# Selective-scan pipeline: finer PSUM pieces for the turned dB·u tile, and a new place for the y summation in the TensorE order

A Trainium2 kernel in raw Bass, reviewed for correctness before it was run.

## The reference

~~~python
import numpy as np
import jax
import jax.numpy as jnp
def _softmax(x, axis=-1):
    return jax.nn.softmax(x, axis=axis)
def _gelu(x):
    return jax.nn.gelu(x, approximate=True)
def _silu(x):
    return jax.nn.silu(x)
def _sigmoid(x):
    return jax.nn.sigmoid(x)
def _layernorm(x, axis=-1, eps=1e-05):
    m = jnp.mean(x, axis=axis, keepdims=True)
    v = jnp.var(x, axis=axis, keepdims=True)
    return (x - m) / jnp.sqrt(v + eps)
def _scatter_add(tgt, idx, src, axis=0):
    return tgt.at[idx].add(src)
def _segment_sum(src, seg, n):
    return jax.ops.segment_sum(src, seg, n)
kernel_name = 'mk_audio_tower_d1_tok_audfeat1024_r4_100dc5'
def setup_inputs(seed: int=0):
    np.random.seed(seed)
    _w = jnp.asarray
    def _rec_inputs():
        import jax
        import jax.numpy as jnp
        _rk = jax.random.key(seed)
        x = 0.00021031 + 1.00007 * jax.random.normal(jax.random.fold_in(_rk, 1), (32, 750, 256), jnp.float32)
        return x
    x = _rec_inputs()
    def _L0_tok_setup():
        import jax, jax.numpy as jnp
        import numpy as np
        DIM = 256
        SEGMENT_SIZE = 256
        DILATION_RATE = 2
        key = jax.random.key(seed)
        x = jax.random.normal(key, (4, 2048, DIM), dtype=jnp.float32)
        return {'x': x}
    _L0_tok_all = _L0_tok_setup()
    _L0_tok_in = {k: v for k, v in _L0_tok_all.items() if k in ()}
    del _L0_tok_all
    def _L0_attn_setup():
        import jax, jax.numpy as jnp
        import numpy as np
        from jax import lax
        D_MODEL = 256
        D_STATE = 16
        D_CONV = 4
        D_INNER = 2 * D_MODEL
        def _selective_scan(u, dt, A, Bm, Cm):
            dA = jnp.exp(jnp.einsum('bld,dn->bldn', dt, A))
            dB = jnp.einsum('bld,bln->bldn', dt, Bm)
            batch, L, D = u.shape
            N = A.shape[1]
            h0 = jnp.zeros((batch, D, N), dtype=u.dtype)
            def step(h, inp):
                dA_i, dB_i, u_i, C_i = inp
                h = dA_i * h + dB_i * u_i[:, :, None]
                y = jnp.einsum('bdn,bn->bd', h, C_i)
                return (h, y)
            xs = (jnp.moveaxis(dA, 1, 0), jnp.moveaxis(dB, 1, 0), jnp.moveaxis(u, 1, 0), jnp.moveaxis(Cm, 1, 0))
            _, ys = lax.scan(step, h0, xs)
            return jnp.moveaxis(ys, 0, 1)
        key = jax.random.key(seed)
        ks = jax.random.split(key, 8)
        s = 0.02
        x = jax.random.normal(ks[0], (2, 256, D_MODEL), dtype=jnp.float32)
        W_in = jax.random.normal(ks[1], (2 * D_INNER, D_MODEL), dtype=jnp.float32) * s
        W_conv = jax.random.normal(ks[2], (D_INNER, 1, D_CONV), dtype=jnp.float32) * s
        b_conv = jnp.zeros((D_INNER,), dtype=jnp.float32)
        W_dt = jax.random.normal(ks[3], (D_INNER, D_INNER), dtype=jnp.float32) * s
        b_dt = jnp.zeros((D_INNER,), dtype=jnp.float32)
        W_B = jax.random.normal(ks[4], (D_STATE, D_INNER), dtype=jnp.float32) * s
        W_C = jax.random.normal(ks[5], (D_STATE, D_INNER), dtype=jnp.float32) * s
        A_log = jnp.log(jnp.tile(jnp.arange(1, D_STATE + 1, dtype=jnp.float32), (D_INNER, 1)))
        W_out = jax.random.normal(ks[6], (D_MODEL, D_INNER), dtype=jnp.float32) * s
        return {'x': x, 'W_in': W_in, 'W_conv': W_conv, 'b_conv': b_conv, 'W_dt': W_dt, 'b_dt': b_dt, 'W_B': W_B, 'W_C': W_C, 'A_log': A_log, 'W_out': W_out}
    _L0_attn_all = _L0_attn_setup()
    _L0_attn_in = {k: v for k, v in _L0_attn_all.items() if k in ('W_in', 'W_conv', 'b_conv', 'W_dt', 'b_dt', 'W_B', 'W_C', 'A_log', 'W_out')}
    del _L0_attn_all
    def _L0_ffn_setup():
        import jax, jax.numpy as jnp
        import numpy as np
        B, S, H, I = (2, 512, 256, 128)
        E, K, G, TG = (64, 8, 8, 4)
        SCALE = 2.5
        CAP = 256
        key = jax.random.key(seed)
        ks = jax.random.split(key, 6)
        hidden_states = jax.random.normal(ks[0], (B, S, H), jnp.float32)
        gate_w = jax.random.normal(ks[1], (E, H), jnp.float32) * 0.02
        gate_bias = jax.random.normal(ks[2], (E,), jnp.float32) * 0.02
        w_gate = jax.random.normal(ks[3], (E, H, I), jnp.float32) * (1.0 / np.sqrt(H))
        w_up = jax.random.normal(ks[4], (E, H, I), jnp.float32) * (1.0 / np.sqrt(H))
        w_down = jax.random.normal(ks[5], (E, I, H), jnp.float32) * (1.0 / np.sqrt(I))
        return {'hidden_states': hidden_states, 'gate_w': gate_w, 'gate_bias': gate_bias, 'w_gate': w_gate, 'w_up': w_up, 'w_down': w_down}
    _L0_ffn_all = _L0_ffn_setup()
    _L0_ffn_in = {k: v for k, v in _L0_ffn_all.items() if k in ('gate_w', 'gate_bias', 'w_gate', 'w_up', 'w_down')}
    del _L0_ffn_all
    return {'x': x, 'L0_attn_W_in': _L0_attn_in['W_in'], 'L0_attn_W_conv': _L0_attn_in['W_conv'], 'L0_attn_b_conv': _L0_attn_in['b_conv'], 'L0_attn_W_dt': _L0_attn_in['W_dt'], 'L0_attn_b_dt': _L0_attn_in['b_dt'], 'L0_attn_W_B': _L0_attn_in['W_B'], 'L0_attn_W_C': _L0_attn_in['W_C'], 'L0_attn_A_log': _L0_attn_in['A_log'], 'L0_attn_W_out': _L0_attn_in['W_out'], 'L0_ffn_gate_w': _L0_ffn_in['gate_w'], 'L0_ffn_gate_bias': _L0_ffn_in['gate_bias'], 'L0_ffn_w_gate': _L0_ffn_in['w_gate'], 'L0_ffn_w_up': _L0_ffn_in['w_up'], 'L0_ffn_w_down': _L0_ffn_in['w_down']}
def reference(x, L0_attn_W_in, L0_attn_W_conv, L0_attn_b_conv, L0_attn_W_dt, L0_attn_b_dt, L0_attn_W_B, L0_attn_W_C, L0_attn_A_log, L0_attn_W_out, L0_ffn_gate_w, L0_ffn_gate_bias, L0_ffn_w_gate, L0_ffn_w_up, L0_ffn_w_down):
    import jax
    import jax.numpy as jnp
    def _L0_tok_ref(x):
        import jax, jax.numpy as jnp
        import numpy as np
        DIM = 256
        SEGMENT_SIZE = 256
        DILATION_RATE = 2
        B, S, D = x.shape
        pad = -S % SEGMENT_SIZE
        x = jnp.pad(x, ((0, 0), (0, pad), (0, 0)))
        x = x.reshape(B, -1, SEGMENT_SIZE, D)
        x = x[:, :, ::DILATION_RATE, :]
        q = k = v = x
        scale = 1.0 / jnp.sqrt(jnp.asarray(D, dtype=x.dtype))
        scores = jnp.einsum('bsqd,bskd->bsqk', q, k) * scale
        probs = jax.nn.softmax(scores, axis=-1)
        attn = jnp.einsum('bsqk,bskd->bsqd', probs, v)
        return attn.reshape(B, -1, D)
    def _L0_attn_ref(x, W_in, W_conv, b_conv, W_dt, b_dt, W_B, W_C, A_log, W_out):
        import jax, jax.numpy as jnp
        import numpy as np
        from jax import lax
        D_MODEL = 256
        D_STATE = 16
        D_CONV = 4
        D_INNER = 2 * D_MODEL
        def _selective_scan(u, dt, A, Bm, Cm):
            dA = jnp.exp(jnp.einsum('bld,dn->bldn', dt, A))
            dB = jnp.einsum('bld,bln->bldn', dt, Bm)
            batch, L, D = u.shape
            N = A.shape[1]
            h0 = jnp.zeros((batch, D, N), dtype=u.dtype)
            def step(h, inp):
                dA_i, dB_i, u_i, C_i = inp
                h = dA_i * h + dB_i * u_i[:, :, None]
                y = jnp.einsum('bdn,bn->bd', h, C_i)
                return (h, y)
            xs = (jnp.moveaxis(dA, 1, 0), jnp.moveaxis(dB, 1, 0), jnp.moveaxis(u, 1, 0), jnp.moveaxis(Cm, 1, 0))
            _, ys = lax.scan(step, h0, xs)
            return jnp.moveaxis(ys, 0, 1)
        batch, L, _ = x.shape
        xz = x @ W_in.T
        x_in, z = jnp.split(xz, 2, axis=-1)
        xc = jnp.moveaxis(x_in, 1, 2)
        xc = lax.conv_general_dilated(xc, W_conv, (1,), [(D_CONV - 1, 0)], dimension_numbers=('NCH', 'OIH', 'NCH'), feature_group_count=D_INNER)
        xc = xc + b_conv[None, :, None]
        xc = jax.nn.silu(xc)
        x_conv = jnp.moveaxis(xc, 1, 2)
        dt = jax.nn.softplus(x_conv @ W_dt.T + b_dt)
        Bm = x_conv @ W_B.T
        Cm = x_conv @ W_C.T
        A = -jnp.exp(A_log)
        y = _selective_scan(x_conv, dt, A, Bm, Cm)
        out = y * jax.nn.silu(z)
        return out @ W_out.T
    def _L0_ffn_ref(hidden_states, gate_w, gate_bias, w_gate, w_up, w_down):
        import jax, jax.numpy as jnp
        import numpy as np
        B, S, H, I = (2, 512, 256, 128)
        E, K, G, TG = (64, 8, 8, 4)
        SCALE = 2.5
        CAP = 256
        b, s, h = hidden_states.shape
        x = hidden_states.reshape(-1, h)
        n = x.shape[0]
        logits = x.astype(jnp.float32) @ gate_w.astype(jnp.float32).T
        scores = jax.nn.sigmoid(logits)
        sfc = scores + gate_bias[None, :]
        group_scores = jax.lax.top_k(sfc.reshape(n, G, E // G), 2)[0].sum(-1)
        gidx = jax.lax.top_k(group_scores, TG)[1]
        gmask = jnp.zeros((n, G), bool).at[jnp.arange(n)[:, None], gidx].set(True)
        smask = jnp.repeat(gmask, E // G, axis=1)
        tmp = jnp.where(smask, sfc, -jnp.inf)
        topk_idx = jax.lax.top_k(tmp, K)[1]
        topk_w = jnp.take_along_axis(scores, topk_idx, axis=1)
        topk_w = topk_w / (topk_w.sum(-1, keepdims=True) + 1e-20)
        topk_w = topk_w * SCALE
        e = topk_idx.reshape(-1)
        token = jnp.repeat(jnp.arange(n), K)
        oh = jax.nn.one_hot(e, E, dtype=jnp.int32)
        pos = jnp.take_along_axis(jnp.cumsum(oh, 0) - 1, e[:, None], 1)[:, 0]
        valid = pos < CAP
        pos_c = jnp.where(valid, pos, CAP)
        buf = jnp.zeros((E, CAP + 1, h), x.dtype).at[e, pos_c].set(x[token])[:, :CAP]
        g = jnp.einsum('ech,ehi->eci', buf, w_gate)
        u = jnp.einsum('ech,ehi->eci', buf, w_up)
        y = jnp.einsum('eci,eih->ech', jax.nn.silu(g) * u, w_down)
        y_slots = y[e, jnp.minimum(pos, CAP - 1)]
        w_slot = topk_w.reshape(-1) * valid.astype(topk_w.dtype)
        out = jnp.zeros((n, h), jnp.float32).at[token].add(y_slots * w_slot[:, None])
        return out.reshape(b, s, h)
    h = _L0_tok_ref(x)
    h = h + _L0_attn_ref(_layernorm(h, axis=-1), L0_attn_W_in, L0_attn_W_conv, L0_attn_b_conv, L0_attn_W_dt, L0_attn_b_dt, L0_attn_W_B, L0_attn_W_C, L0_attn_A_log, L0_attn_W_out)
    h = h + _L0_ffn_ref(_layernorm(h, axis=-1), L0_ffn_gate_w, L0_ffn_gate_bias, L0_ffn_w_gate, L0_ffn_w_up, L0_ffn_w_down)
    return h
_drawn_inputs = setup_inputs
def setup_inputs(seed=0):
    import zlib
    import numpy as np
    out = dict(_drawn_inputs(seed))
    spreads = {'L0_attn_b_conv': (0.0, 0.8), 'L0_attn_b_dt': (0.0, 0.8)}
    factors = {'L0_attn_W_in': 8.0,
     'L0_attn_W_conv': 8.0,
     'L0_attn_W_dt': 8.0,
     'L0_attn_W_B': 8.0,
     'L0_attn_W_C': 8.0,
     'L0_attn_A_log': 8.0,
     'L0_attn_W_out': 8.0,
     'L0_ffn_gate_w': 8.0,
     'L0_ffn_gate_bias': 8.0,
     'L0_ffn_w_gate': 8.0,
     'L0_ffn_w_up': 8.0,
     'L0_ffn_w_down': 8.0}
    for name, (base, spread) in spreads.items():
        noise = np.random.default_rng([zlib.crc32(name.encode()), seed]).standard_normal(out[name].shape)
        drawn = base * np.exp(spread * noise) if base else spread * noise
        out[name] = jnp.asarray(drawn.astype(out[name].dtype))
    for name, factor in factors.items():
        out[name] = (out[name] * factor).astype(out[name].dtype)
    return out
~~~

## The kernel before

This version passed the check below.

Parts that the change does not touch are left out, as marked.

~~~python
from contextlib import ExitStack
import concourse.bass as bass
from concourse import mybir
F32 = mybir.dt.float32
BF16 = mybir.dt.bfloat16
U32 = mybir.dt.uint32
I32 = mybir.dt.int32
ALU = mybir.AluOpType
ACT = mybir.ActivationFunctionType
AX = mybir.AxisListType
P = 128
D = 256
SEG = 256
DIL = 2
NSEG = 3
L = NSEG * P
DI = 512
CH = DI // P
KD = D // P
NS = 16
GN = 4
NG = NS // GN
PIECES = ((0, 1), (1, 3))
PB = len(PIECES)
CG = 4
TAPS = 4
NE = 64
EPS = 1e-5
G = 8
GE = NE // G
SLOTS = 256
TOPG = 4
TOPK = 8
SCALE = 2.5
FAR = -3.0e38
TAKEN = -3.2e38
ABSENT = 3.2e38
ROUTE_STEPS = 14
def after(eng, sem, count):
    if isinstance(count, int) and count <= 0:
        return
    eng.wait_ge(sem, count)
POOL_PART = (3, 11, 12, 15,)
DIAG = (9,)
SCALED = NS - len(DIAG)
def scaled_before(k):
    return k - sum(d < k for d in DIAG)
SLOTTED = (("X2T0", "XN1", "X0", "X2", "Z0", "Z2", "D0", "D2", "CB", "YT0", "BT", "PT", "AT0", "DU1", "O0"),
           ("XN0", "X2T1", "X1", "X3", "Z1", "LG", "S", "D1", "D3", "YT1", "YT2", "DU0", "AT1", "DU2", "O1"))
LAG = {**dict.fromkeys(("S", "PT", "AT0", "AT1",), 2),
       **dict.fromkeys(("XN0", "XN1", "X0", "X1", "X2", "X3", "Z0", "Z1", "Z2", "D0", "D1", "D2", "D3", "CB", "BT", "DU0",
                           "DU1", "DU2",), 1),
       **dict.fromkeys(("YT0", "YT1", "YT2", "O0", "O1",), -1),
       **dict.fromkeys(("X2T0", "X2T1", "LG",), -3)}
def sequence_phase(nc, x, w, bc_dram, h_out, x_tab, ch_tab):
    NB, S, _ = x.shape
    TAIL = (S - (NSEG - 1) * SEG + DIL - 1) // DIL
    with ExitStack() as ctx:
        def sb(name, shape, dt=F32):
            return ctx.enter_context(nc.sbuf_tensor(name, shape, dt))
        def ps(name, shape):
            return ctx.enter_context(nc.psum_tensor(name, shape, F32))
        def sem(name):
            return ctx.enter_context(nc.semaphore(name))
        w_in = sb("w_in", [P, KD, 2 * DI])
        w_dt = sb("w_dt", [P, CH, DI])
        w_bc = sb("w_bc", [P, CH, 2 * NS])
        w_out = sb("w_out", [P, CH, D])
        w_gt = sb("w_gt", [P, KD, NE])
        w_cv = sb("w_cv", [P, CH, TAPS])
        b_cv = sb("b_cv", [P, CH])
        b_dt = sb("b_dt", [P, CH])
        a_neg = sb("a_neg", [P, CH, NS])
        ident = sb("ident", [P, P])
        xs = sb("xs", [P, NSEG, D])
        xt = sb("xt", [P, KD, L])
        h1 = sb("h1", [P, NSEG, D])
        h2 = sb("h2", [P, NSEG, D])
        turned = sb("turned", [P, KD, L])
        turned2 = sb("turned2", [P, KD, L])
        normed1 = sb("normed1", [P, NSEG, D])
        normed2 = sb("normed2", [P, NSEG, D])
        probs_of = normed1[:, :, :].rearrange("p s d -> p (s d)").rearrange("p (j s k) -> p j s k", j=2, s=NSEG)
        prob, prob_t = probs_of[:, 0, :, :], probs_of[:, 1, :, :]
        dt = [sb(f"dt{q}", [P, CH, L]) for q in range(2)]
        zs_t = [sb(f"zs_t{q}", [P, NSEG, DI]) for q in range(2)]
        dtu_t = [sb(f"dtu_t{q}", [P, NSEG, DI]) for q in range(2)]
        dbu_t = [sb(f"dbu_t{q}", [P, NSEG, DI]) for q in range(2)]
        b_t = [sb(f"b_t{q}", [P, NSEG, NS]) for q in range(2)]
        xin = sb("xin", [P, CH, TAPS - 1 + L])
        u = sb("u", [P, CH, L])
        soft = sb("soft", [P, CH, L])
        yz_t = sb("yz_t", [P, NSEG, DI])
        yz = sb("yz", [P, CH, L])
        bc_rows = sb("bc_rows", [P, L])
        c_all = sb("c_all", [P, NS, L])
        diag = sb("diag", [P, len(DIAG), NSEG, P])
        decay = [sb(f"decay{j}", [P, CH, L]) for j in range(4)]
        hid = [sb(f"hid{j}", [P, CH, L]) for j in range(4)]
        bias = sb("bias", [P, NE])
        denom = sb("denom", [P, NSEG, NE])
        score = sb("score", [P, NSEG, NE])
        biased = sb("biased", [P, NSEG, NE])
        masked = sb("masked", [P, NSEG, NE])
        left = denom
        halves = denom[:, :, :].rearrange("p s e -> p (s e)").rearrange("p (j n k) -> p j n k", j=2, k=GE // 2)
        quarters = masked[:, :, :].rearrange("p s e -> p (s e)").rearrange("p (j n k) -> p j n k", j=4, k=GE // 4)
        best = sb("best", [P, 4, NSEG * G])
        gsum = sb("gsum", [P, NSEG, G])
        gtop = sb("gtop", [P, NSEG, G])
        gleft = sb("gleft", [P, NSEG, G])
        top8 = sb("top8", [P, NSEG, TOPK])
        wsum = sb("wsum", [P, NSEG])
        winv = sb("winv", [P, NSEG])
        weight = sb("weight", [P, NSEG, NE])
        chosen = sb("chosen", [P, CG, NSEG, NE // CG], BF16)
        rmax = sb("rmax", [P, NSEG])
        nmax = sb("nmax", [P, NSEG])
        rsum = sb("rsum", [P, NSEG])
        rinv = sb("rinv", [P, NSEG])
        stat = [sb(f"stat{j}", [P, NSEG, 6]) for j in range(2)]
        mv = [sb(f"mv{j}", [P, NSEG, 2]) for j in range(2)]
        lnv = [sb(f"lnv{j}", [P, NSEG]) for j in range(2)]
        rs0 = [sb(f"rs0{j}", [P, NSEG]) for j in range(2)]
        nw = [sb(f"nw{j}", [P, 2, NSEG]) for j in range(2)]
        rstd = [sb(f"rstd{j}", [P, NSEG]) for j in range(2)]
        epsc = sb("epsc", [P, 1])
        psB = ps("psB", [P, NSEG, 512])
        psY = ps("psY", [P, NSEG, DI])
        psM = [ps(f"psM{j}", [P, 512]) for j in range(2)]
        s_w = sem("weights_loaded")
        s_a0 = sem("a_log_exped")
        s_const = sem("constants_set")
        s_id0 = sem("ident_cleared")
        s_idn = sem("ident_set")
        s_x = sem("x_loaded")
        s_h1st, s_hb = sem("h1_stored"), sem("h1_back")
        s_bcw = sem("bc_rows_stored")
        s_C = [sem(f"c_loaded{g}") for g in range(NG)]
        s_hst = sem("h_stored")
        s_xst = sem("x2_stored")
        s_wst = sem("weights_stored")
        s_cst = sem("chosen_stored")
        s_in = [sem(f"slot_filled{j}") for j in range(2)]
        s_out = [sem(f"slot_emptied{j}") for j in range(2)]
        s_bs = sem("dbu_scaled")
        s_dg = sem("diagonals_ready")
        s_bp = sem("dbu_last_part_scaled")
        s_bt = sem("dbu_turned")
        s_dec = sem("decay_ready")
        s_go = sem("scan_begun")
        s_h = sem("scan_piece_done")
        s_hc = sem("hc_ready")
        s_ys = sem("y_summed")
        s_yz = sem("y_gated")
        s_rm, s_nm, s_ri = sem("row_max"), sem("neg_max"), sem("sums_inverted")
        s_st = [sem(f"stats{j}") for j in range(2)]
        s_mv = [sem(f"mean_var{j}") for j in range(2)]
        s_lv = [sem(f"log_var{j}") for j in range(2)]
        s_r0 = [sem(f"rstd_first{j}") for j in range(2)]
        s_nw = [sem(f"newton{j}") for j in range(2)]
        s_rs = [sem(f"rstd_ready{j}") for j in range(2)]
        s_xn = [sem(f"normed{j}") for j in range(2)]
        s_cv = [sem(f"conv_taps{j}") for j in range(2)]
        s_u = sem("u_ready")
        s_de = [sem(f"dt_exp{j}") for j in range(2)]
        s_dl = [sem(f"dt_log{j}") for j in range(2)]
        s_dt = [sem(f"dt_ready{j}") for j in range(2)]
        s_dtu = sem("dtu_ready")
        s_rt = sem("routing_step")
        s_wg = sem("weighing_step")
        s_wgt, s_ch = sem("expert_weights_ready"), sem("chosen_ready")
        def flat(t):
            return t[:, :, :].rearrange("p s e -> p (s e)")
        def slot(name):
            return 0 if name in SLOTTED[0] else 1
        def number(name, batch):
            names = SLOTTED[slot(name)]
            at = names.index(name)
            ahead = [LAG[o] - LAG[name] + (i <= at) for i, o in enumerate(names)]
            return sum(min(max(batch + a, 0), NB) for a in ahead)
        def last_of(*names):
            turns = sorted(names, key=lambda o: (-LAG[o], SLOTTED[slot(o)].index(o)))
            return {slot(o): o for o in turns}.values()
        def each(eng, body):
            for b in range(-2, NB + 3):
                body(b, b % 2, scans=0 <= b < NB, back=0 <= b - 1 < NB, late=0 <= b - 2 < NB,
                     routed=0 <= b - 3 < NB, front=0 <= b + 1 < NB, early=0 <= b + 2 < NB)
        block = ctx.enter_context(nc.Block())
        @block.sync
        def _(sp):
            def wait(sem, count):
                after(sp, sem, count)
            def load_x(a):
                sp.dma_start(xs[:, 0:NSEG - 1, :],
                             x[a, 0:(NSEG - 1) * SEG, :].rearrange("(s p j) d -> j p s d", s=NSEG - 1, j=DIL)[0]
                             ).then_inc(s_x, 16)
                sp.dma_start(xt[:, :, 0:(S + DIL - 1) // DIL],
# ... lines 199 to 235 left out
            def load_weights():
# ... lines 237 to 247 left out
                for done in (s_hst, s_xst, s_wst, s_cst):
                    sp.sem_inc(done, 16)
            def body(b, q, scans, back, late, routed, front, early):
                n, m, a, o, r = b + 1, b - 1, b + 2, b - 2, 1 - q
                if late:
# ... lines 253 to 259 left out
                if late:
                    store_x2(o)
                if back:
                    load_h1(m)
                if front:
# ... lines 265 to 307 left out
        def _(act):
# ... lines 309 to 411 left out
            def negated_a():
# ... lines 413 to 416 left out
                act.wait_ge(s_a0, 2)
            def body(b, q, scans, back, late, routed, front, early):
                a, n, m, o, c, r = b + 2, b + 1, b - 1, b - 2, b - 3, 1 - q
                for k in range(NS):
                    if b == -1 and k == 0:
                        negated_a()
                    of = None
                    if k < NS - 2 and scans:
                        of = (b, q, k + 2)
                    elif k >= NS - 2 and front:
                        of = (n, r, k + 2 - NS)
                    if k == 2:
# ... lines 429 to 463 left out
                    if k == 9:
                        if back:
                            copy_yz(m, 0)
                            copy_yz(m, 1)
                    if k == 10:
                        if front:
                            copy_b(n, r)
                        if back:
                            copy_yz(m, 2)
                    if k == 12:
# ... lines 474 to 507 left out
        def _(dve):
# ... lines 509 to 515 left out
            def scan_piece(b, k, j):
# ... lines 517 to 523 left out
                else:
                    dve.wait_ge(s_h, PB * s + j)
                lo, hi = 512 * PIECES[j][0], 512 * PIECES[j][1]
                h = flat(hid[k % 4])
                nc.vector.tensor_tensor_scan(h[:, lo:hi], flat(decay[k % 4])[:, lo:hi], flat(psB)[:, lo:hi],
# ... lines 529 to 693 left out
            def weigh(m):
# ... lines 695 to 707 left out
                ).then_inc(s_wgt, 1)
            def body(b, q, scans, back, late, routed, front, early):
                a, n, m, o, c, r = b + 2, b + 1, b - 1, b - 2, b - 3, 1 - q
                for k in range(NS):
                    if back and not scans and k == 0:
                        nc.vector.engine_nop().then_inc(s_go, 1)
                    if k == 0:
# ... lines 715 to 718 left out
                    if k == 2:
                        if late:
                            second_stats(o)
                        if back:
                            gate(m, r)
                    if k == 3:
# ... lines 725 to 748 left out
                    if k == 7:
                        if routed:
                            pick_groups(c)
                        if scans:
                            spread_b(b, q)
                        if routed:
                            pick_experts(c)
                    if k == 8:
                        if front:
                            finish_dt(n, r, 0)
                        if routed:
                            choose(c)
                    if k == 9:
                        if front:
                            finish_dt(n, r, 1)
                        if routed:
                            weigh(c)
                        if front:
                            drive(n, r, 0)
                            drive(n, r, 1)
                    if k == 13:
                        if early:
                            attended(a)
                    if k == 14:
                        if early:
                            first_stats(a)
                    if k == 15:
                        if early:
                            newton(a, 0)
                        if back:
                            add_block(m, 0)
                    if scans:
                        for j in range(PB):
                            scan_piece(b, k, j)
            each(dve, body)
        @block.tensor
        def _(pe):
            def emptied(name, b):
                after(pe, s_out[slot(name)], number(name, b) - 1)
            def copied(name, b):
                pe.wait_ge(s_out[slot(name)], number(name, b))
            def turn_dbu(b, q, k, j):
                s = NS * b + k
                if j == 0 and k in DIAG:
                    pe.wait_ge(s_dg, b + 1)
                elif j == 0:
                    pe.wait_ge(s_bs, SCALED * b + scaled_before(k) + 1)
                    if k in POOL_PART:
                        pe.wait_ge(s_bp, len(POOL_PART) * b + POOL_PART.index(k) + 1)
                after(pe, s_h, PB * (s - 1) + j + 1)
                for i in range(4 * PIECES[j][0], 4 * PIECES[j][1]):
                    c, t = divmod(i, NSEG)
                    if k in DIAG:
                        last = nc.tensor.matmul(flat(psB)[:, i * P:(i + 1) * P], dtu_t[q][:, t, c * P:(c + 1) * P],
                                                diag[:, DIAG.index(k), t, :], start=True, stop=True)
                    else:
                        last = nc.tensor.transpose(flat(psB)[:, i * P:(i + 1) * P],
                                                   dbu_t[k % 2][:, t, c * P:(c + 1) * P], ident[:, :])
                last.then_inc(s_bt, 1)
            def sum_y(b, k):
                s = NS * b + k
                pe.wait_ge(s_hc, s + 1)
                if k == 0:
                    after(pe, s_yz, b)
                for t in range(NSEG):
                    for c in range(CH):
                        last = nc.tensor.matmul(psY[:, t, c * P:(c + 1) * P], hid[k % 4][:, c, t * P:(t + 1) * P],
                                                ident[:, :], is_transpose=True, start=(k == 0 and c == 0),
                                                stop=(k == NS - 1 and c == CH - 1), skip_group_check=True)
                last.then_inc(s_ys, 1)
            def turn(name, b, blocks):
                emptied(name, b)
                for i, src in enumerate(blocks):
                    last = nc.tensor.transpose(psM[slot(name)][:, i * P:(i + 1) * P], src, ident[:, :])
                last.then_inc(s_in[slot(name)], 1)
            def turn_normed1(b, kd):
                pe.wait_ge(s_xn[0], b + 1)
                turn(f"XN{kd}", b, [normed1[:, s, kd * P:(kd + 1) * P] for s in range(NSEG)])
            def turn_normed2(b, kd):
                pe.wait_ge(s_xn[1], b + 1)
                turn(f"X2T{kd}", b, [normed2[:, s, kd * P:(kd + 1) * P] for s in range(NSEG)])
            def turn_probs(b):
                copied("S", b)
                turn("PT", b, [prob[:, s, :] for s in range(NSEG)])
            def scores(b):
                pe.wait_ge(s_x, 48 * (b + 1))
                emptied("S", b)
                for s in range(NSEG):
                    for kd in range(KD):
                        t = xt[:, kd, s * P:(s + 1) * P]
                        last = nc.tensor.matmul(psM[slot("S")][:, s * P:(s + 1) * P], t, t, start=(kd == 0),
                                                stop=(kd == KD - 1))
                last.then_inc(s_in[slot("S")], 1)
            def attend(b, part):
                name = f"AT{part}"
                copied("PT", b)
                emptied(name, b)
                for i, s in enumerate(((0, 1), (2,))[part]):
                    last = nc.tensor.matmul(psM[slot(name)][:, i * D:(i + 1) * D], prob_t[:, s, :], xs[:, s, :],
                                            start=True, stop=True)
                last.then_inc(s_in[slot(name)], 1)
            def project_xin(b, c):
                name = f"X{c}"
                if b == 0:
                    pe.wait_ge(s_w, 176)
                if c == 0:
                    for turned_to in last_of("XN0", "XN1"):
                        copied(turned_to, b)
                emptied(name, b)
                for k in range(KD):
                    last = nc.tensor.matmul(psM[slot(name)][:, 0:L], w_in[:, k, c * P:(c + 1) * P], turned[:, k, :],
                                            start=(k == 0), stop=(k == KD - 1))
                last.then_inc(s_in[slot(name)], 1)
            def project_z(b, t):
                name = f"Z{t}"
                emptied(name, b)
                for k in range(KD):
                    last = nc.tensor.matmul(psM[slot(name)][:, :], turned[:, k, t * P:(t + 1) * P],
                                            w_in[:, k, DI:2 * DI], start=(k == 0), stop=(k == KD - 1))
                last.then_inc(s_in[slot(name)], 1)
            def project_dt(n, c):
                name = f"D{c}"
                if c == 0:
                    pe.wait_ge(s_u, n + 1)
                emptied(name, n)
                for k in range(CH):
                    last = nc.tensor.matmul(psM[slot(name)][:, 0:L], w_dt[:, k, c * P:(c + 1) * P], u[:, k, :],
                                            start=(k == 0), stop=(k == CH - 1))
                last.then_inc(s_in[slot(name)], 1)
            def project_bc(b):
                pe.wait_ge(s_u, b + 1)
                emptied("CB", b)
                to = psM[slot("CB")]
                for k in range(CH):
                    last = nc.tensor.matmul(to[0:2 * NS, 0:L], w_bc[:, k, :], u[:, k, :], start=(k == 0),
                                            stop=(k == CH - 1))
                last.then_inc(s_in[slot("CB")], 1)
            def turn_b(b):
                copied("CB", b)
                emptied("BT", b)
                for t in range(NSEG):
                    last = nc.tensor.transpose(psM[slot("BT")][:, t * P:(t + 1) * P],
                                               bc_rows[:, t * P:(t + 1) * P], ident[:, :])
                last.then_inc(s_in[slot("BT")], 1)
            def turn_dtu(b, t):
                if t == 0:
                    pe.wait_ge(s_dtu, 2 * (b + 1))
                turn(f"DU{t}", b, [u[:, c, t * P:(t + 1) * P] for c in range(CH)])
            def turn_yz(b, t):
                if t == 0:
                    pe.wait_ge(s_yz, b + 1)
                turn(f"YT{t}", b, [yz_t[:, t, c * P:(c + 1) * P] for c in range(CH)])
            def project_out(b, part):
                name = f"O{part}"
                if part == 0:
                    for turned_to in last_of("YT0", "YT1", "YT2"):
                        copied(turned_to, b)
                emptied(name, b)
                for i, s in enumerate(((0, 1), (2,))[part]):
                    for c in range(CH):
                        last = nc.tensor.matmul(psM[slot(name)][:, i * D:(i + 1) * D], yz[:, c, s * P:(s + 1) * P],
                                                w_out[:, c, :], start=(c == 0), stop=(c == CH - 1))
                last.then_inc(s_in[slot(name)], 1)
            def route(b):
                for name in last_of("X2T0", "X2T1"):
                    copied(name, b)
                emptied("LG", b)
                for s in range(NSEG):
                    for kd in range(KD):
                        last = nc.tensor.matmul(psM[slot("LG")][:, s * NE:(s + 1) * NE],
                                                turned2[:, kd, s * P:(s + 1) * P], w_gt[:, kd, :],
                                                start=(kd == 0), stop=(kd == KD - 1))
                last.then_inc(s_in[slot("LG")], 1)
            pe.wait_ge(s_idn, 1)
            def body(b, q, scans, back, late, routed, front, early):
                a, n, m, o, c = b + 2, b + 1, b - 1, b - 2, b - 3
                for k in range(NS):
                    if scans:
                        turn_dbu(b, q, k, 0)
                    if k == 2:
                        if front:
                            project_xin(n, 0)
                    if k == 5:
                        if front:
                            project_z(n, 2)
                        if routed:
                            route(c)
                    if scans:
                        turn_dbu(b, q, k, 1)
                    if scans and k >= 3:
                        sum_y(b, k - 3)
                    if back and k < 3:
                        sum_y(m, k + NS - 3)
                    if k == 0:
                        if front:
                            turn_normed1(n, 0)
                        if routed:
                            turn_normed2(c, 0)
                    if k == 1:
                        if routed:
                            turn_normed2(c, 1)
                        if front:
                            turn_normed1(n, 1)
                    if k == 2:
                        if front:
                            project_xin(n, 1)
                            project_xin(n, 2)
                    if k == 3:
                        if front:
                            project_xin(n, 3)
                            project_z(n, 0)
                    if k == 4:
                        if front:
                            project_z(n, 1)
                    if k == 5:
                        if early:
                            scores(a)
                        if front:
                            project_dt(n, 0)
                    if k == 6:
                        if front:
                            project_dt(n, 1)
                    if k == 7:
                        if front:
                            project_dt(n, 2)
                            project_dt(n, 3)
                    if k == 8:
                        if front:
                            project_bc(n)
                    if k == 9:
                        if back:
                            turn_yz(m, 0)
                            turn_yz(m, 1)
                    if k == 10:
                        if back:
                            turn_yz(m, 2)
                        if front:
                            turn_b(n)
                    if k == 11:
                        if early:
                            turn_probs(a)
                        if front:
                            turn_dtu(n, 0)
                    if k == 12:
                        if early:
                            attend(a, 0)
                            attend(a, 1)
                    if k == 13:
                        if front:
                            turn_dtu(n, 1)
                            turn_dtu(n, 2)
                    if k == 14:
                        if back:
                            project_out(m, 0)
                    if k == 15:
                        if back:
                            project_out(m, 1)
            each(pe, body)
def count_phase(nc, ch_tab, diff, total, NT):
    R = NT + 1
    UB = 4
    NJ = NE // UB
    assert R <= P
    with ExitStack() as ctx:
        def sb(name, shape, dt=F32):
            return ctx.enter_context(nc.sbuf_tensor(name, shape, dt))
        def sem(name):
            return ctx.enter_context(nc.semaphore(name))
        chosen = sb("n_chosen", [P, CG, NT + 2, NE // CG], BF16)
        step = [sb(f"n_step{q}", [P, NT + 1, NE // CG], BF16) for q in range(2)]
        tri = sb("n_tri", [P, P + 1], BF16)
        prior = sb("n_prior", [P, P], BF16)
        apart_i = sb("n_apart_i", [P, P], I32)
        apart = sb("n_apart", [P, P], BF16)
        psU = [ctx.enter_context(nc.psum_tensor(f"n_psU{j}", [P, 2, 512], F32)) for j in range(2)]
        psT = [ctx.enter_context(nc.psum_tensor(f"n_psT{j}", [P, 512], F32)) for j in range(2)]
        s_ld = [sem(f"n_chosen_loaded{g}") for g in range(CG)]
        s_pad = sem("n_padded")
        s_t0, s_t1, s_t2 = sem("n_tri_ones"), sem("n_tri_cut"), sem("n_tri_ready")
        s_ap = sem("n_apart_ready")
        s_one = sem("n_ones_set")
        s_st = sem("n_steps_ready")
        s_u = sem("n_diff_product")
        s_uc = [sem(f"n_diff_copied{q}") for q in range(2)]
        s_tp, s_tot = sem("n_total_product"), sem("n_total_ready")
        block = ctx.enter_context(nc.Block())
        def diff_of(j):
            return diff[0:R, j * UB:(j + 1) * UB, 0:P + 1].rearrange("p (a b) c -> p a b c", b=2)
        def product(q):
            return psU[q][0:R, :, 0:2 * (P + 1)].rearrange("p a (b c) -> p a b c", b=2)
        @block.sync
        def _(sp):
            for g in range(CG):
                sp.dma_start(chosen[:, g, 1:NT + 1, :], ch_tab[g]).then_inc(s_ld[g], 16)
        @block.gpsimd
        def _(pool):
            nc.gpsimd.memset(tri[:, :], 1.0).then_inc(s_t0, 1)
            nc.gpsimd.memset(prior[:, :], 1.0).then_inc(s_t0, 1)
            pool.wait_ge(s_t0, 2)
            nc.gpsimd.affine_select(out=tri[:, 0:P], in_=tri[:, 0:P], compare_op=ALU.is_ge, fill=0.0,
                                    base=0, pattern=[[1, P]], channel_multiplier=-1).then_inc(s_t1, 1)
            nc.gpsimd.iota(apart_i[:, :], pattern=[[1, P]], base=0, channel_multiplier=-1).then_inc(s_ap, 1)
            nc.gpsimd.affine_select(out=prior[:, :], in_=prior[:, :], compare_op=ALU.is_ge, fill=0.0,
                                    base=-1, pattern=[[1, P]], channel_multiplier=-1).then_inc(s_t1, 1)
        @block.tensor
        def _(pe):
            pe.wait_ge(s_t1, 2)
            def differences(j):
                q, i = j % 2, j // 2
                g = j // (NJ // CG)
                if j % (NJ // CG) == 0:
                    pe.wait_ge(s_st, g + 1)
                after(pe, s_uc[q], i)
                for k in range(UB):
                    e = (j * UB + k) % (NE // CG)
                    last = nc.tensor.matmul(psU[q][0:R, k // 2, (k % 2) * (P + 1):(k % 2 + 1) * (P + 1)],
                                            step[g % 2][:, :, e], tri[:, :], start=True, stop=True)
                last.then_inc(s_u, 1)
            for j in range(NJ):
                differences(j)
            for q in range(2):
                pe.wait_ge(s_uc[q], NJ // 2)
            nc.tensor.matmul(psT[0][0:R, 0:NE], prior[0:R, 0:R], diff[0:R, :, P], start=True,
                             stop=True).then_inc(s_tp, 1)
            pe.wait_ge(s_t2, 1)
            nc.tensor.matmul(psT[1][0:R, 0:NE], apart[0:R, 0:R], diff[0:R, :, P], start=True,
                             stop=True).then_inc(s_tp, 1)
        @block.scalar
        def _(act):
            for i in range(NJ // 2):
                act.wait_ge(s_u, 2 * i + 1)
                nc.scalar.activation(diff_of(2 * i), product(0), ACT.Copy).then_inc(s_uc[0], 1)
            act.wait_ge(s_tp, 2)
            nc.scalar.activation(total[0:R, :], psT[1][0:R, 0:NE], ACT.Copy).then_inc(s_tot, 1)
        @block.vector
        def _(dve):
            nc.vector.memset(chosen[:, :, 0, :], 0.0)
            nc.vector.memset(chosen[:, :, NT + 1, :], 0.0).then_inc(s_pad, 1)
            nc.vector.memset(diff[0:R, :, P + 1:P + 2], 1.0).then_inc(s_one, 1)
            dve.wait_ge(s_one, 1)
            nc.vector.memset(diff[0:1, :, P + 1:P + 2], 0.0).then_inc(s_one, 1)
            dve.wait_ge(s_ap, 1)
            nc.vector.tensor_scalar(apart[:, :], apart_i[:, :], 0.0, None, ALU.max).then_inc(s_t2, 1)
            dve.wait_ge(s_pad, 1)
            def steps(g):
                dve.wait_ge(s_ld[g], 16)
                after(dve, s_u, (g - 1) * (NJ // CG))
                nc.vector.tensor_tensor(step[g % 2][:, :, :], chosen[:, g, 1:NT + 2, :], chosen[:, g, 0:NT + 1, :],
                                        ALU.subtract).then_inc(s_st, 1)
            steps(0)
            steps(1)
            for i in range(NJ // 2):
                dve.wait_ge(s_u, 2 * i + 2)
                nc.vector.tensor_copy(diff_of(2 * i + 1), product(1)).then_inc(s_uc[1], 1)
                if i in (1, 3):
                    steps(2 + i // 2)
            dve.wait_ge(s_tp, 2)
            nc.vector.tensor_copy(diff[0:R, :, P], psT[0][0:R, 0:NE]).then_inc(s_tot, 1)
            dve.wait_ge(s_one, 2)
            dve.wait_ge(s_tot, 2)
def expert_phase(nc, w, x_tab, diff, total, h_out, NT):
    NTOK = NT * P
    CAP = SLOTS
    NH = CAP // P
    XW = D + NE
    EB = 8
    AHEAD = 4
    LOCATED = 6
    PAIR = 2
    FIN = 5
    R = NT + 1
    UW = P + 2
    W = PAIR * NH
    I = w["gate"].shape[2]
    assert I == P
    with ExitStack() as ctx:
        def sb(name, shape, dt=F32):
            return ctx.enter_context(nc.sbuf_tensor(name, shape, dt))
        def sem(name):
            return ctx.enter_context(nc.semaphore(name))
# ... lines 1129 to 1157 left out
        psL = [ctx.enter_context(nc.psum_tensor(f"e_psL{p}", [P, 512], F32)) for p in range(2)]
        psG = [ctx.enter_context(nc.psum_tensor(f"e_psG{j}", [P, KD, CAP], F32)) for j in range(2)]
        psU = [ctx.enter_context(nc.psum_tensor(f"e_psU{j}", [P, 2, CAP], F32)) for j in range(2)]
        psO = [ctx.enter_context(nc.psum_tensor(f"e_psO{j}", [P, NH, D], F32)) for j in range(2)]
# ... lines 1162 to 1288 left out
        def _(dve):
# ... lines 1290 to 1361 left out
            for e in range(NE):
# ... lines 1363 to 1367 left out
                scale(e)
                if e % PAIR == 0 and e + AHEAD < NE:
                    if e > 0:
                        find_rows((e + AHEAD) // PAIR)
# ... lines 1372 to 1375 left out
def audio_tower_kernel(nc, x, w, out):
    NT = x.shape[0] * NSEG
    bc_dram = nc.dram_tensor("bc_rows_dram", (2, 2 * NS, L), F32, kind="Internal").ap()
    ch_tab = nc.dram_tensor("chosen_dram", (CG, P, NT, NE // CG), BF16, kind="Internal").ap()
    x_tab = nc.dram_tensor("x2_weights_dram", (NT * P, D + NE), F32, kind="Internal").ap()
    sequence_phase(nc, x, w, bc_dram, out, x_tab, ch_tab)
    with ExitStack() as ctx:
        diff = ctx.enter_context(nc.sbuf_tensor("count_differences", [P, NE, P + 2], BF16))
        total = ctx.enter_context(nc.sbuf_tensor("tokens_before_tile", [P, NE], F32))
        count_phase(nc, ch_tab, diff, total, NT)
        expert_phase(nc, w, x_tab, diff, total, out, NT)
def kernel(**inputs):
# ... lines 1388 to 1415 left out
    w = {k: nc.dram_tensor(f"in_{k}_dram", v.shape, F32, kind="ExternalInput").ap() for k, v in host.items()}
    NB = host["x"].shape[0]
    out = nc.dram_tensor("out_dram", (NB * L + SLOTS, D), F32, kind="ExternalOutput").ap()
# ... lines 1419 to 1422 left out
~~~

## The change

The scan over the 1536 columns of `psB` is cut into three one-bank pieces instead of one bank and then two. VectorE can then start, finish and hand back each PSUM bank sooner, and TensorE can refill a bank as soon as its own piece has been scanned. The `sum_y` matmuls move up between the first turned piece and the later ones, so that TensorE does useful work while it waits for VectorE to release the next bank.

~~~diff
--- before.py
+++ after.py
@@ -19,9 +19,9 @@
 KD = D // P
 NS = 16
 GN = 4
 NG = NS // GN
-PIECES = ((0, 1), (1, 3))
+PIECES = ((0, 1), (1, 2), (2, 3))
 PB = len(PIECES)
 CG = 4
 TAPS = 4
 NE = 64
@@ -924,8 +924,12 @@
                 a, n, m, o, c = b + 2, b + 1, b - 1, b - 2, b - 3
                 for k in range(NS):
                     if scans:
                         turn_dbu(b, q, k, 0)
+                    if scans and k >= 3:
+                        sum_y(b, k - 3)
+                    if back and k < 3:
+                        sum_y(m, k + NS - 3)
                     if k == 2:
                         if front:
                             project_xin(n, 0)
                     if k == 5:
@@ -934,12 +938,8 @@
                         if routed:
                             route(c)
                     if scans:
                         turn_dbu(b, q, k, 1)
-                    if scans and k >= 3:
-                        sum_y(b, k - 3)
-                    if back and k < 3:
-                        sum_y(m, k + NS - 3)
                     if k == 0:
                         if front:
                             turn_normed1(n, 0)
                         if routed:
~~~

## The check

The check is the build for the chip, then a run in the instruction-level simulator with its race detector on. The run must end, and the outputs must be finite and agree with the reference within bounds. The ways it can end:

A. it passes
B. a data race: two accesses to the same memory (SBUF, PSUM or DRAM) that nothing orders, a PSUM bank conflict among them
C. a semaphore race: a wait that different increments can meet, or an increment or clear that is not ordered with a wait and can change what the wait sees
D. deadlock or hang: instructions wait on each other for ever, whether the build finds the cycle, the simulator stops, or the run times out
E. NaN or inf turns up in an output or on the way
F. wrong values: finite, but they differ from the reference by more than the check allows
G. a read of memory that was never written or still holds another tile's data, or an access out of bounds
H. the build refuses the kernel: no space, an operand or instruction that the hardware rules do not allow, or a check of the builder such as low-precision accumulation
I. the chip stops the program with an error

## The review, before the run

**Least trusted: the pieces TensorE writes against the pieces VectorE scans.** `PIECES` now has three entries, so `PB` is 3. VectorE follows it: `for j in range(PB): scan_piece(b, k, j)` scans columns 0:512, 512:1024 and 1024:1536.

TensorE does not loop over `PB`. Its body, shown whole, calls `turn_dbu(b, q, k, 0)` and `turn_dbu(b, q, k, 1)` and nothing else. In `turn_dbu`, `range(4 * PIECES[j][0], 4 * PIECES[j][1])` gives blocks 0–3 for j=0 and now only 4–7 for j=1. Blocks 8–11, the third bank of `psB`, are never written. Under the old `(1, 3)` the second call covered blocks 4–11.

**Counts on `s_bt` and `s_h`.** TensorE adds 2 to `s_bt` per step, while VectorE adds 3 to `s_h`. The wait in `scan_piece` is in a left-out part; by the pattern of `dve.wait_ge(s_h, PB * s + j)` it should be `s_bt >= PB*s + j + 1`.

Trace from batch 0:
- s=0: the two turns bring `s_bt` to 2. Pieces 0 and 1 run, and `s_h` becomes 2.
- Piece 2 waits for `s_bt >= 3`.
- TensorE moves to k=1 and `turn_dbu(…, 1, 0)`. It needs `s_h >= 3*0+0+1 = 1`, which is met. It also needs `s_bs >= 2`, which by the visible ACT lookahead should be prepared before batch 0. It rewrites bank 0 and `s_bt` becomes 3.
- Piece 2 of s=0 is released by the wrong increment. The scan reads `flat(psB)[:, 1024:1536]`, which nothing has written. That data is NaN in the simulator, and it enters `hid[0]`.

If the run went on, it would also lock:
- Piece (1,0) needs 4, and `turn(1,1)` gives it.
- Pieces (1,1) and (1,2) need 5 and 6, and `turn(2,0)` and `turn(2,1)` give them.
- Piece (2,0) needs 7, which only `turn(3,0)` can give. That turn waits for `s_h >= 7`, which is piece (2,0) itself.

So there is a cycle at step 2, but the unwritten bank is read two steps earlier. The first report is NaN if the simulator checks values on the way, an unwritten read if it names it so, and a hang if it checks only outputs.

**PSUM budget.** `psB` takes 3 banks, `psY` 3 and `psM` 2, which makes 8. No other visible code writes `psB`, and it belongs to the first phase, so bank 2 holds no earlier data of this kernel.

**Bank reuse and collisions.** The refill of banks 0 and 1 waits on `PB * (s - 1) + j + 1` of `s_h`, the matching scan piece. VectorE reading bank 2 while TensorE writes bank 0 uses different banks. No data race seen.

**Semaphore race.** All `s_bt` increments come from TensorE in order, and `s_h` comes from VectorE alone. The fault is in the count, not in an unordered increment.

**Moved `sum_y`.** It waits on `s_hc >= s+1` for step k-3 and reads `hid[(k-3) % 4]`. Moving it ahead of `turn_dbu(…, 1)` makes piece 1 of step k depend on `s_hc` for step k-3. That product needs the scan of step k-3 and no piece of step k, so the move alone closes no cycle. The `psY` flags, `start=(k == 0 and c == 0)` once per bank, are unchanged.

**Scan carry.** The new boundary at 1024 lies inside a channel (L=384). Pieces with j>0 wait for the previous piece through `s_h`, so the carry is ordered. The initial operand is in left-out code.

**Shapes and build.** Every piece is 512 columns in one bank, which is legal. The kernel uses explicit semaphores, so the build is not expected to find the cycle. The `psM` slot numbering and the two later phases do not use `PB` in the visible code.

Chances: A 1%, B 3%, C 2%, D 27%, E 36%, F 2%, G 27%, H 1%, I 1%.

Forecast: E.

## The result

The version read memory that it had not written, or went out of bounds.

~~~text
RuntimeError: Attempt to read data for psum tensor psB (id: 1) accessed memory that's uninitialized
~~~

## The repair

A later version passed the same check. Against the failing version:

~~~diff
--- before.py
+++ after.py
@@ -933,18 +933,19 @@
                         if front:
                             project_xin(n, 0)
                     if k == 5:
                         if front:
                             project_z(n, 2)
                         if routed:
                             route(c)
                     if scans:
                         turn_dbu(b, q, k, 1)
+                        turn_dbu(b, q, k, 2)
                     if k == 0:
                         if front:
                             turn_normed1(n, 0)
                         if routed:
                             turn_normed2(c, 0)
                     if k == 1:
                         if routed:
                             turn_normed2(c, 1)
                         if front:
~~~

## Why

The fault lies between `PIECES = ((0, 1), (1, 2), (2, 3))` and the TensorE body. The constant now gives three pieces, so `PB` is 3. VectorE follows it by itself through `for j in range(PB):` and `scan_piece(b, k, j)`. With `lo, hi = 512 * PIECES[j][0], 512 * PIECES[j][1]`, its pieces are columns 0:512, 512:1024 and 1024:1536 of `flat(psB)`.

TensorE has no such loop. Its body names the pieces one by one, `turn_dbu(b, q, k, 0)` and `turn_dbu(b, q, k, 1)`. Inside, `range(4 * PIECES[j][0], 4 * PIECES[j][1])` now covers blocks 0–3 and 4–7. Under the old `(1, 3)` the second call covered blocks 4–11. Blocks 8–11, which are columns 1024:1536 and the third bank of `psB`, are therefore never written.

The semaphore did not stop the reader. Each call of `turn_dbu` ends with `last.then_inc(s_bt, 1)`, so TensorE adds 2 per step where three pieces are consumed. The wait of VectorE on `s_bt` is inferred, by analogy with `dve.wait_ge(s_h, PB * s + j)`, to ask for `PB*s + j + 1`.

On that reading the order in batch 0 is as follows:
- Step 0 brings `s_bt` to 2, and pieces 0 and 1 are scanned.
- Piece 2 waits for 3.
- TensorE reaches `turn_dbu` for step 1, piece 0. It needs `s_h` at `PB * (s - 1) + j + 1` = 1, which is met, so it rewrites bank 0 and raises `s_bt` to 3.
- That increment releases piece 2 of step 0, whose bank nothing has written.

The tool then reports: "Attempt to read data for psum tensor psB (id: 1) accessed memory that's uninitialized". A semaphore cannot tell which piece an increment stands for. One missing call shifts every later count.

The repair adds one line, `turn_dbu(b, q, k, 2)`, after the second call. It writes blocks 8–11 and makes three increments per step. The refill wait for j=2 comes with it, through `after(pe, s_h, PB * (s - 1) + j + 1)`. This cures the fault and does not merely silence the check: the bank now holds the data that the scan expects, each increment again belongs to its own piece, and the later version passed.

The move of `sum_y` ahead of the second piece has nothing to do with the fault. The repair leaves it where the change put it. The repair also keeps the three one-bank pieces, so that split passes the check once TensorE serves it.

The message names only the tensor, not which trip raised the error. On the same inferred wait, a cycle would follow if the read were let through (not run). `s_bt` would stand at 6 after step 2. On TensorE the next refill, step 3 piece 0, would wait for `s_h` at 7. On VectorE step 2 piece 0, which would raise `s_h` to 7, would wait for `s_bt` at 7, which only that refill could give.

## On a chip

Yes, by the code and the Trainium skill page "PSUM — Partial Sum Buffer", which says that a kernel starts with whatever the previous kernel on that core left in PSUM, or zeros in a fresh process. The scan would take those bytes as its input in the third bank, with no message, and the short count of `s_bt` would then be likely to hang the kernel (not run).

## The review in hindsight

The review named the cause but chose another letter. The deciding step was right: "TensorE does not loop over `PB`", followed by the block count that left blocks 8–11 unwritten. The trace that showed the third piece released by an increment meant for another bank rests on an inferred wait but fits the tool message, and it correctly placed the bad read ahead of the later cycle.

The step that went wrong was "The first report is NaN if the simulator checks values on the way, an unwritten read if it names it so, and a hang if it checks only outputs." It left open how the tool would name the event, then weighted the resulting value above the access itself, with E at 36% and G at 27%. Its own trace ended in a read of a bank "which nothing has written", and that read comes before any NaN can enter `hid[0]`. The earliest event in the trace pointed to G.

## What to carry to other kernels

When a change lengthens a table of pieces, look up every user of that table and check whether each one loops over its length or names the indices by hand. Count increments per step against pieces consumed per step: a counting semaphore that is short by one lets the next step's increment release the wrong piece. When a trace ends in a read of PSUM that nothing wrote, name that access as the first failure, ahead of the values or the hang that would follow it.
